# A change to a kernel

A Trainium2 kernel in raw Bass. Each change is traced through the code before it is run; then its result is given, and at the end why.

## The inputs

The reference program's inputs, by name, type and shape:

~~~text
x: float32 [1, 1024, 128]
ctx_1024: float32 [1, 6404, 128]
mask_1x1xSxS2_ik1: int32 [1, 1, 1024, 6404]
L0_attn_W_in: float32 [128, 4096]
L0_attn_b_in: float32 [4096]
L0_attn_W_out: float32 [1024, 128]
L0_attn_b_out: float32 [128]
L0_ffn_router_W: float32 [128, 8]
L0_ffn_router_b: float32 [8]
L0_ffn_W1: float32 [8, 128, 512]
L0_ffn_b1: float32 [8, 512]
L0_ffn_W2: float32 [8, 512, 128]
L0_ffn_b2: float32 [8, 128]
L1_attn_Wq: float32 [128, 1024]
L1_attn_Wk: float32 [128, 512]
L1_attn_Wv: float32 [128, 512]
L1_attn_Wo: float32 [1024, 128]
L1_xattn_Wv: float32 [8, 8]
L1_xattn_Wk: float32 [8, 8]
L1_xattn_Wq: float32 [8, 8]
L1_xattn_Wo: float32 [128, 128]
L1_xattn_bo: float32 [128]
L1_ffn_ln1_w: float32 [128]
L1_ffn_ln1_b: float32 [128]
L1_ffn_w_qkv: float32 [128, 384]
L1_ffn_w_proj: float32 [128, 128]
L1_ffn_ln2_w: float32 [128]
L1_ffn_ln2_b: float32 [128]
L1_ffn_gate_w: float32 [128, 8]
L1_ffn_gate_b: float32 [8]
L1_ffn_w1: float32 [8, 128, 512]
L1_ffn_w2: float32 [8, 512, 128]
~~~

## The kernel

This version passes the check below. Parts that the changes do not touch are left out, as marked.

~~~python
from contextlib import ExitStack, nullcontext
import numpy as np
import concourse.bass as bass
from concourse import mybir
from concourse.alu_op_type import AluOpType as ALU
F32 = mybir.dt.float32
BF16 = mybir.dt.bfloat16
I32 = mybir.dt.int32
ACT = mybir.ActivationFunctionType
AX = mybir.AxisListType
P = 128
T = 1024
HALF = 512
NT = T // P
KEYS = 6404
NC = -(-KEYS // P)
KPAD = NC * P
HEADS = 16
GROUPS = HEADS // 4
PAIRS = HEADS // 2
D0 = 64
D1 = 32
D8 = 8
EXPERTS = 8
FF = 512
# ... lines 26 to 35 left out
    def sem(self, name):
        self.sems.append(self.nc.alloc_semaphore(f"{self.stage}_{name}"))
        return self.sems[-1]
    def sb(self, name, shape, dt=F32):
        return self.ctx.enter_context(self.nc.sbuf_tensor(f"{self.stage}_{name}", shape, dt))
# ... lines 41 to 47 left out
    def __init__(self, eng, sem, base=0):
        self.eng, self.sem, self.base, self.n = eng, sem, base, 0
# ... lines 50 to 54 left out
def half(ap, h):
    return ap[:, h * HALF:(h + 1) * HALF]
def distance_attention(nc, PS, x, w, Y):
    PIECE = NT // 2
    BODIES = PAIRS + 2
    LAST = PAIRS - 1
# ... lines 61 to 70 left out
    with ExitStack() as ctx:
# ... lines 72 to 78 left out
        rows = n.sb("rows", [P, 2])
        Q = n.sb("Q", [P, T])
        K = n.sb("K", [P, T])
        sq = n.sb("sq", [P, 2, T])
        V = n.sb("V", [P, 3, NT, P])
        G = n.sb("G", [P, 3, T])
        D = n.sb("D", [P, 2, 2, NT, T])
# ... lines 86 to 91 left out
        onesb = n.sb("onesb", [P, P], BF16)
        eps = n.sb("eps", [P, 1])
        rec = n.sb("rec", [P, T])
        H = n.sb("H", [P, T])
        s_const, s_set = n.sem("const"), n.sem("set")
        s_w = [n.sem("w0"), n.sem("w1")]
        s_made, s_taken = n.sem("made"), n.sem("taken")
        s_sq, s_q2, s_dve = n.sem("sq"), n.sem("q2"), n.sem("dve")
        s_root, s_log, s_exp = n.sem("root"), n.sem("log"), n.sem("exp")
        s_sum, s_rl, s_rec, s_gr = n.sem("sum"), n.sem("rl"), n.sem("rec"), n.sem("gr")
        s_add, s_pv, s_h, s_proj = n.sem("add"), n.sem("pv"), n.sem("h"), n.sem("proj")
        def slot(b, k):
            return 2 * (TURN[b, k] % 2)
        def flat(t):
            return t.rearrange("q a b -> q (a b)")
# ... lines 107 to 356 left out
def layer_norm(nc, PS, name, onesd, resid, to, Y=None, bias=None, keep=None, also=None, scale=None, shift=None):
    with ExitStack() as ctx:
# ... lines 359 to 364 left out
        s_set, s_z, s_mean, s_d, s_sq, s_var, s_ln, s_r, s_m, s_out = (
            n.sem(k) for k in ("set", "z", "mean", "d", "sq", "var", "ln", "r", "m", "out"))
        free = [b for b in range(8) if Y is None or b not in (Y, Y + 1)]
# ... lines 368 to 417 left out
def context_mlp(nc, PS, x, w, Y, cross):
    RING = 3
# ... lines 420 to 423 left out
    with ExitStack() as ctx:
        n = Names(nc, ctx, "mlp")
        C = n.sb("C", [P, 2, RING, 2 * P])
        A = n.sb("A", [P, RING, T])
        W = n.sb("W", [P, 2 * P])
# ... lines 429 to 437 left out
        s_mask, s_looked, s_dve = n.sem("mask"), n.sem("looked"), n.sem("dve")
        s_w, s_c = n.sem("w"), [n.sem("c0"), n.sem("c1")]
# ... lines 440 to 451 left out
        def flat(t):
            return t.rearrange("q a b -> q (a b)")
        with nc.Block() as block:
# ... lines 455 to 463 left out
            def _(pe):
# ... lines 465 to 488 left out
                def step(i, b):
                    first = isinstance(i, int)
# ... lines 491 to 515 left out
            def _(dve):
# ... lines 517 to 527 left out
                def look(t):
                    dve.wait_ge(s_mask, 64 * t + 16)
                    dve.scalar_tensor_tensor(differ[:, :], M[:, :], 0.0, hidden0[:, :], ALU.is_equal, ALU.not_equal,
                                             accum_out=counts[:, bass.ds(t, 1)]).then_inc(s_looked, 1)
                    dve.wait_ge(s_looked, t + 1)
# ... lines 533 to 584 left out
def routed_mlp(nc, PS, name, x, ident, w, func, weighted, early=None):
    Y = (4, 6)
    with ExitStack() as ctx:
        n = Names(nc, ctx, name)
        W = n.sb("W", [P, 2, 2 * FF])
        A = n.sb("A", [P, 2, T])
# ... lines 591 to 599 left out
        E = n.sb("E", [P, NT, EXPERTS])
# ... lines 601 to 603 left out
        s_small, s_w = n.sem("small"), [n.sem("w0"), n.sem("w1")]
        s_logits, s_dve, s_e, s_gates, s_gt, s_gtc = (n.sem(k) for k in ("logits", "dve", "e", "gates", "gt", "gtc"))
        s_h, s_a, s_y, s_comb = (n.sem(k) for k in ("h", "a", "y", "comb"))
        def flat(t):
            return t.rearrange("q a b -> q (a b)")
        with nc.Block() as block:
# ... lines 610 to 670 left out
            def _(act):
# ... lines 672 to 674 left out
                if weighted:
                    act.wait_ge(s_dve, 4)
                    act.activation(flat(E), flat(E), ACT.Exp).then_inc(s_e, 1)
                act.wait_ge(s_small, 16)
                def activate(e, f):
# ... lines 680 to 682 left out
                    if weighted:
                        act.activation(A[:, f % 2, :], of, func, bias=bias1[:, bass.ds(e * FC + f, 1)]).then_inc(s_a, 1)
                    else:
                        act.activation(A[:, f % 2, :], of, func).then_inc(s_a, 1)
# ... lines 687 to 690 left out
            def _(dve):
# ... lines 692 to 710 left out
                gates = dve.tensor_tensor(G[:, :, :], L[:, :, :], top[:, :, :].to_broadcast(all8), ALU.is_equal)
                if weighted:
                    own.up(gates)
                    dve.wait_ge(s_e, 1)
# ... lines 715 to 719 left out
                    gates = dve.tensor_tensor(G[:, :, :], G[:, :, :], top[:, :, :].to_broadcast(all8), ALU.mult)
# ... lines 721 to 733 left out
                if weighted:
                    dve.wait_ge(s_gt, 1)
                    dve.tensor_copy(GT[:, :], flat(PS[0:EXPERTS, 2:4, :])).then_inc(s_gtc, 1)
# ... lines 737 to 739 left out
class Arena:
    def __init__(self, tile):
        self.tile, self.at = tile, 0
    def take(self, shape, dt=F32):
        words = int(np.prod(shape)) // (2 if dt == BF16 else 1)
        of = self.tile[:, self.at:self.at + words]
        self.at += words
        if dt == BF16:
            of = of.bitcast(BF16)
        if len(shape) == 2:
            of = of.rearrange("q (a b) -> q a b", b=shape[1])
        elif len(shape) == 3:
            of = of.rearrange("q (a b c) -> q a b c", b=shape[1], c=shape[2])
        return of
ARENA = 18944
class RotaryTiles:
    def __init__(self, nc, ctx, a, arena, wo2):
        n = Names(nc, ctx, "rotpre")
        self.a = a
        self.W = arena.take([2 * GROUPS, 2 * P])
        self.C = arena.take([2 * GROUPS, 2, T])
        self.wv = arena.take([HALF])
# ... lines 762 to 764 left out
    def early(self, eng):
        a = self.a
        eng.dma_start(self.W[:, :, :], a["rot_w"].rearrange("o p f -> p o f")).then_inc(self.s_in, 16)
        eng.dma_start(self.wv[:, :], a["rot_wv"]).then_inc(self.s_in, 16)
        eng.dma_start(self.wo2[:, :, :], a["rot_wo"]).then_inc(self.s_in, 16)
        for o in range(2 * GROUPS):
            eng.dma_start(self.C[:, o, :, :], a["rot_tables"][o]).then_inc(self.s_in, 16)
def rotary_operands(nc, PS, name, x, pre, Q, K, Qb, Kb, V, wo):
# ... lines 773 to 779 stand in the diff
            return t.rearrange("q a b -> q (a b)")
        def result(o):
            return (Q if o < GROUPS else K)[:, o % GROUPS, :]
        def low(o):
            return (Qb if o < GROUPS else Kb)[:, o % GROUPS, :]
        with nc.Block() as block:
            @block.tensor
            def _(pe):
                pe.wait_ge(pre.s_in, pre.LOADED)
                for i, o in enumerate(ORDER):
                    for eo in range(2):
                        if i:
                            pe.wait_ge(s_ta, 2 * i - 1 + eo)
                        for h in range(2):
                            last = pe.matmul(PS[:, 2 * eo + h, :], pre.W[:, o, eo * P:(eo + 1) * P], half(x, h),
# ... lines 795 to 798 left out
                    pe.matmul(PS[:, 4 + i % 4, :], x[:, i * P:(i + 1) * P], pre.wv[:, :], start=True, stop=True
                              ).then_inc(s_prod, 1)
            @block.vector
            def _(dve):
# ... lines 803 to 815 stand in the diff
                    if i == NT - 2:
                        act.wait_ge(s_wo, 1)
                    act.wait_ge(s_prod, i + 1)
                    act.activation(V[:, i, :], PS[:, 4 + i % 4, :], ACT.Copy).then_inc(s_vals, 1)
                    act.wait_ge(s_sum, i + 1)
                    act.activation(low(o), result(o), ACT.Copy).then_inc(s_cast, 1)
            @block.gpsimd
# ... lines 823 to 834 stand in the diff
        with nc.Block() as block:
# ... lines 836 to 842 stand in the diff
            def _(pool):
                pool.memset(vst.rearrange("q a b c -> q (a b c)"), 1.0).then_inc(s_set, 1)
# ... lines 845 to 853 stand in the diff
                                     W[:, 2 * P:3 * P], start=True, stop=True, skip_group_check=True)
                last.then_inc(s_v, 1)
            @block.scalar
            def _(act):
                act.wait_ge(s_qk, 1)
# ... lines 859 to 912 stand in the diff
                def _(sp):
# ... lines 914 to 951 stand in the diff
                        last = pe.matmul(PS[32 * r:32 * r + 32, PV, :], stationary(c, ps // 2, r), E[:, at % NE, r, :],
                                         start=(c == 0), stop=(c == NT - 1), skip_group_check=True)
                    last.then_inc(s_pv, 1)
                def sums(ps, k):
                    if k == 0 and ps:
# ... lines 957 to 963 stand in the diff
                    for i, e in enumerate(of):
                        for r in range(4):
                            last = pe.matmul(PS[32 * r:32 * r + 32, SUM, :], ones[:, :], e[:, r, :], start=(k == 0),
                                             stop=(k == 3 and i == len(of) - 1), skip_group_check=True)
                    last.then_inc(s_on, 1)
                def spread(ps):
                    pe.wait_ge(s_o, ps + 1)
                    if ps:
                        pe.wait_ge(s_rl, ps)
# ... lines 973 to 1007 stand in the diff
                values(LAST, NT - 1)
                if pairs:
                    sums(LAST, 3)
                else:
                    spread(LAST)
# ... lines 1013 to 1015 left out
            def _(act):
                if early is not None:
                    early.early_scalar(act)
                nc.scalar.preload_act_table_set("natural_log_exp_and_others")
                def copy(ps):
# ... lines 1021 to 1023 left out
                    act.activation(O[:, ps % 2, :], PS[:, PV, :], ACT.Copy).then_inc(s_o, 1)
                def inverse(ps):
                    act.wait_ge(s_on, 4 * (ps + 1) if pairs else ps + 1)
                    if ps:
                        act.wait_ge(s_h, ps)
                    act.activation(rec[:, :], PS[:, SUM, :], ACT.Ln).then_inc(s_rl, 1)
                    act.wait_ge(s_rl, ps + 1)
# ... lines 1031 to 1042 stand in the diff
                        inverse(ps - 1)
                copy(LAST)
# ... lines 1045 to 1051 stand in the diff
                    pool.tensor_tensor(H[:, ps // 2, ps % 2 * HALF:(ps % 2 + 1) * HALF], O[:, ps % 2, :], rec[:, :], ALU.mult
                                       ).then_inc(s_h, 1)
                for ps in range(PASSES):
# ... lines 1055 to 1061 stand in the diff
                                               flat(E[:, (at + 1) % NE, :, :]), ALU.add).then_inc(s_add, 1)
                        if k == 1 and ps:
                            product(ps - 1)
            @block.vector
# ... lines 1066 to 1086 stand in the diff
                    own.done()
                    own.up(dve.tensor_copy(part_of(1), mr[:, 1, :, :]))
                    own.done()
# ... lines 1090 to 1103 stand in the diff
                dve.wait_ge(s_y, 2)
CROSS_SCALE = 1.0 / float(np.sqrt(np.float32(P)))
CROSS_BLOCKS = [(0, 0), (0, 1), (1, 0), (1, 1), (0, 2), (2, 0)]
CROSS_ROWS = len(CROSS_BLOCKS) * D8
ROWS = CROSS_ROWS + 4
class CrossTiles:
    def __init__(self, nc, ctx, a, cross, arena):
        n = Names(nc, ctx, "crpre")
        self.a, self.cross, self.arena = a, cross, arena
        self.K = arena.take([4, KPAD], BF16)
        self.wq = arena.take([P])
        self.wq8 = arena.take([PAIRS * P])
        self.kh8 = arena.take([PAIRS * P])
        self.heads = arena.take([HEADS])
        self.rows = arena.take([4])[:, 0:3]
        self.sel = arena.take([P])
        self.wo = arena.take([GROUPS * P])
        self.wout = arena.take([P])
        self.s_w, self.s_later = n.sem("w"), n.sem("later")
        self.s_k = [n.sem("k0"), n.sem("k1")]
    def rows_of(self, eng, s, g):
        n = len(CROSS_BLOCKS)
        for b, (_, j) in enumerate(CROSS_BLOCKS):
            to = 64 * s + b
            of = self.cross["k"][j, g * 32:(g + 1) * 32, :].rearrange("(u s i) t -> s i u t", s=2, i=D8)
            eng.dma_start(self.K[to:to + n * (D8 - 1) + 1:n, 2 * (g % 2):2 * (g % 2) + 2, :], of[s]
                          ).then_inc(self.s_k[g % 2], 16)
    def keys(self, sp, g):
        for s in range(2):
            self.rows_of(sp, s, g)
    def weights(self, eng, s_w, *loads):
        for to, of in loads:
            eng.dma_start(to, of).then_inc(s_w, 16)
# ... lines 1137 to 1142 left out
    def aux(self, eng, g):
        at = 2 * (g % 2)
        for s in range(2):
            to = 64 * s + CROSS_ROWS
            eng.dma_start(self.K[to:to + 4, at:at + 2, :], self.cross["kaux"].unsqueeze(1).to_broadcast([4, 2, KPAD])
                          ).then_inc(self.s_k[g % 2], 16)
# ... lines 1149 to 1155 left out
def cross_main(nc, PS, name, x, cross, tiles, On, qf, flag):
    PASSES = 2 * GROUPS
    BLOCKS = 4 * NC
    UNITS = BLOCKS // 3
    STEPS = NC // 3
    NE = 6
    assert BLOCKS % 3 == 0 and NC % 3 == 0 and UNITS == 4 * STEPS
    bad = cross["bad"]
    V = cross["V"]
    K = tiles.K
    X = {}
    for ps in range(PASSES):
# ... lines 1168 to 1170 left out
        return sum(1 for q, _ in X if q <= ps)
# ... lines 1172 to 1175 left out
    def spare(ps):
        return 6 + (ps + 1) % 2
    with ExitStack() as ctx:
        n = Names(nc, ctx, name)
        Q = n.sb("Q", [P, PAIRS, T], BF16)
        E = n.sb("E", [P, NE, 3, HALF])
        vst = n.sb("vst", [P, 3, 3, 4, 32])
        qa = n.sb("qa", [P, T])
        kh = n.sb("kh", [P, HEADS])
# ... lines 1185 to 1190 left out
        O = n.sb("O", [P, 2, HALF])
        rec = n.sb("rec", [P, HALF])
        s_set, s_kh = n.sem("set"), n.sem("kh")
        s_qn, s_qa, s_qf, s_piece, s_q = (n.sem(k) for k in ("qn", "qa", "qf", "piece", "q"))
        s_s, s_e, s_v, s_pv = (n.sem(k) for k in ("s", "e", "v", "pv"))
        s_xp, s_xc, s_o, s_on, s_y, s_dve = (n.sem(k) for k in ("xp", "xc", "o", "on", "y", "dve"))
        def flat(t):
            return t.rearrange("q a b -> q (a b)")
        with nc.Block() as block:
            @block.gpsimd
            def _(pool):
                pool.memset(vst.rearrange("q a b c e -> q (a b c e)"), 1.0).then_inc(s_set, 1)
                pool.memset(one[:, :], 1.0).then_inc(s_set, 1)
# ... lines 1204 to 1313 left out
            def _(act):
# ... lines 1315 to 1317 left out
                for at in range(PASSES * UNITS):
# ... lines 1319 to 1322 left out
                    act.activation(flat(E[:, at % NE, :, :]), flat(PS[:, 3 * (at % 2):3 * (at % 2) + 3, :]), ACT.Exp,
                                   scale=CROSS_SCALE).then_inc(s_e, 1)
# ... lines 1325 to 1405 left out
def cross_general(nc, PS, name, w, V, pre, qf, wide, ident, flag):
# ... lines 1407 to 1409 left out
    with ExitStack() as ctx:
        n = Names(nc, ctx, name)
        Q = n.sb("Q", [P, 4, T], BF16)
        K = pre.K
        E, ET = (t[:, 0:2 * W3].rearrange("q (b f) -> q b f", b=2) for t in (pre.wq8, pre.kh8))
        left, HT = wide[:, 0:2, :], wide[:, 2, :]
        out = wide[:, 3, :].rearrange("q (t f) -> q t f", f=P)
        parts = pre.arena.take([3, T], BF16)
        mask = n.sb("mask", [P, KEYS], I32)
        bias = n.sb("bias", [P, KPAD])
        S = n.sb("S", [P, KPAD])
        ones = n.sb("ones", [P, D8])
        top = n.sb("top", [P, 1])
        rec = n.sb("rec", [P, 1])
        s_set, s_ld, s_mask = n.sem("set"), n.sem("ld"), n.sem("mask")
        s_bias = n.sem("bias")
        s_s, s_add = n.sem("s"), n.sem("add")
        s_top, s_sub = n.sem("top"), n.sem("sub")
        s_e, s_t, s_tc = n.sem("e"), n.sem("t"), n.sem("tc")
        s_pv = n.sem("pv")
        s_rec = n.sem("rec")
# ... lines 1431 to 1438 left out
        def tiles(eng, body, before=None):
# ... lines 1440 to 1445 left out
        with nc.Block() as block:
            @block.sync
            def _(sp):
              with when(sp, flag, 0):
# ... lines 1450 to 1460 left out
                def masks(g, t):
# ... lines 1462 to 1465 left out
            def _(pe):
              with when(pe, flag, 0):
                pe.sem_inc(s_pv, 2)
                pe.sem_inc(s_t, 2)
                def tile(g, t):
                    pe.wait_ge(s_ld, g * loads + loads)
                    for j in range(4):
# ... lines 1473 to 1480 left out
                        def weigh(i, b):
# ... lines 1482 to 1487 left out
                            first = isinstance(i, int)
# ... lines 1489 to 1506 left out
            def _(act):
              with when(act, flag, 0):
                act.sem_inc(s_e, 2)
                def tile(g, t):
                    for j in range(4):
# ... lines 1512 to 1514 left out
                        def exponentials(i, b):
                            act.wait_ge(s_t, u * STEPS + i + 1)
                            act.activation(E[:, b, :], S[:, bass.ds(i * W3, W3)], ACT.Exp, scale=CROSS_SCALE).then_inc(s_e, 1)
# ... lines 1518 to 1520 left out
            def _(dve):
              with when(dve, flag, 0):
# ... lines 1523 to 1526 left out
                dve.memset(Q.rearrange("q a b -> q (a b)"), 0.0).then_inc(s_set, 1)
                dve.memset(K.rearrange("q a b -> q (a b)"), 0.0).then_inc(s_set, 1)
                dve.memset(ones[:, :], 1.0).then_inc(s_set, 1)
                dve.memset(bias[:, KEYS:KPAD], PADDED).then_inc(s_set, 1)
                dve.wait_ge(s_set, 4)
                dve.tensor_copy(parts[:, 0, :], qf[:, :]).then_inc(s_part, 1)
                for r in range(2):
                    dve.wait_ge(s_part, 2 * r + 1)
                    of = qf[:, :] if r == 0 else left[:, 0, :]
                    dve.tensor_tensor(left[:, r, :], of, parts[:, r, :], ALU.subtract).then_inc(s_part, 1)
                    dve.wait_ge(s_part, 2 * r + 2)
                    dve.tensor_copy(parts[:, r + 1, :], left[:, r, :]).then_inc(s_part, 1)
                def tile(g, t):
                    dve.wait_ge(s_mask, (g * NT + t) * 16 + 16)
                    dve.tensor_scalar(bias[:, 0:KEYS], mask[:, :], 0, MASKED, ALU.is_equal, ALU.mult).then_inc(s_bias, 1)
                    dve.wait_ge(s_bias, g * NT + t + 2)
                    for j in range(4):
                        u = (g * NT + t) * 4 + j
                        dve.wait_ge(s_e, u * STEPS + 2)
                        def add(i, b):
                            at = bass.ds(i * W3, W3)
                            dve.wait_ge(s_s, u * STEPS + i + 1)
                            dve.tensor_tensor(S[:, at], PS[:, b, 0:W3], bias[:, at], ALU.add).then_inc(s_add, 1)
                        steps(dve, add)
                        dve.wait_ge(s_add, u * STEPS + STEPS + 2)
                        dve.tensor_reduce(top[:, :], S[:, :], AX.X, ALU.max).then_inc(s_top, 1)
                        dve.wait_ge(s_top, u + 1)
                        dve.tensor_scalar(S[:, :], S[:, :], top[:, 0:1], None, ALU.subtract).then_inc(s_sub, 1)
# ... lines 1555 to 1561 left out
                        dve.reciprocal(rec[:, :], PS[:, 7, 0:1]).then_inc(s_rec, 1)
                        dve.wait_ge(s_rec, u + 1)
                        dve.tensor_scalar(out[:, bass.ds(t, 1), bass.ds(g * 32 + j * D8, D8)].rearrange("q a b -> q (a b)"),
                                          PS[:, 6, 0:D8], rec[:, 0:1], None, ALU.mult).then_inc(s_o, 1)
# ... lines 1566 to 1569 left out
def cross_attention(nc, PS, x, a, cross, tiles, On, ident):
    with ExitStack() as ctx:
        n = Names(nc, ctx, "cross")
        flag = n.sb("flag", [1, 1], I32)
        qf = tiles.arena.take([T])
        w = {"mask": a["mask"], "k": cross["k"], "q": nc.dram_tensor("cross_q", (3, P, T), BF16).ap()}
        cross_main(nc, PS, "crat", x, cross, tiles, On, qf, flag)
        cross_general(nc, PS, "crgen", w, cross["V"], tiles, qf, On, ident, flag)
def last_block(nc, PS, x, a, onesd, ident, identb, cols):
    with ExitStack() as ctx:
        n = Names(nc, ctx, "last")
        normed = n.sb("normed", [P, T])
        xa = n.sb("xa", [P, T])
        xxa = n.sb("xxa", [P, T])
        layer_norm(nc, PS, "lastn1", onesd, x, normed, scale=cols[:, 2:3], shift=cols[:, 3:4])
        with ExitStack() as inner:
            m = Names(nc, inner, "lastat")
            Q = m.sb("Q", [P, 1, T])
            K = m.sb("K", [P, GROUPS, T])
            Qb = m.sb("Qb", [P, 1, T], BF16)
            Kb = m.sb("Kb", [P, GROUPS, T], BF16)
            vst = m.sb("vst", [P, NT, HEADS, 32])
# ... lines 1592 to 1601 stand in the diff
def decoder(nc, a, out):
    with ExitStack() as ctx:
        n = Names(nc, ctx, "all")
        PS = ctx.enter_context(nc.psum_tensor("banks", [P, 8, HALF], F32))
        x = n.sb("x", [P, T])
        onesd = n.sb("onesd", [P, P])
        ident = n.sb("ident", [P, P])
        identb = n.sb("identb", [P, P], BF16)
        cols = n.sb("cols", [P, 8])
        s_in, s_mem, s_out = n.sem("in"), n.sem("mem"), n.sem("stored")
        with nc.Block() as block:
            @block.sync
            def _(sp):
                sp.dma_start(x[:, :], a["xT"]).then_inc(s_in, 16)
                sp.dma_start(ident[:, :], a["ident"]).then_inc(s_in, 16)
                sp.dma_start(identb[:, :], a["identb"]).then_inc(s_in, 16)
# ... lines 1618 to 1630 left out
        with ExitStack() as mid:
            m = Names(nc, mid, "mid")
            wide = m.sb("wide", [P, GROUPS, T])
            wo = m.sb("wo", [P, HALF])
            arena = m.sb("arena", [P, ARENA])
            tiles = CrossTiles(nc, mid, a, cross, Arena(arena))
            with ExitStack() as inner:
                r = Names(nc, inner, "rot")
                K = r.sb("K", [P, GROUPS, T])
                Qb = r.sb("Qb", [P, GROUPS, T], BF16)
                Kb = r.sb("Kb", [P, GROUPS, T], BF16)
                V = r.sb("V", [P, NT, HALF])
                pre = RotaryTiles(nc, inner, a, Arena(arena), V[:, NT - 2:NT, :])
# ... lines 1644 to 1648 left out
                ES = tiles.K[:, 2:4, :].rearrange("q a t -> q (a t)").bitcast(F32)[:, 0:8 * HALF]
                tiled_attention(nc, PS, "rotat", lambda g: wide[:, g, :], lambda g: K[:, g, :], lambda g: Qb[:, g, :],
                                lambda g: Kb[:, g, :],
                                lambda c, g, r: V[:, c, g * P + 32 * r:g * P + 32 * r + 32], 0.5, wo, wide, identb,
                                early=tiles, ES=ES.rearrange("q (a b c) -> q a b c", b=4, c=HALF), spare=tail)
# ... lines 1654 to 1669 left out
    return np.concatenate([c.transpose(0, 2, 1), c], axis=2)
def _experts(w1, w2):
    w2 = w2.reshape(EXPERTS, FC, P, P).transpose(0, 2, 1, 3).reshape(EXPERTS, P, FF)
    return np.concatenate([w1, w2], axis=2)
# ... lines 1674 to 1686 left out
def _rotary(wq, wk, wv, wo):
    cos, sin = _angles(2 * HALF)
    weights = [np.stack([wq[:, 0::2], wq[:, 1::2]])]
# ... lines 1690 to 1694 left out
    weights = np.stack(weights).reshape(2, 2, P, GROUPS, P).transpose(0, 3, 2, 1, 4).reshape(2 * GROUPS, P, 2 * P)
    tables = np.stack(tables).astype(np.float32).reshape(2, 2, GROUPS, P, T).transpose(0, 2, 3, 1, 4)
    wo = wo.reshape(GROUPS, P, 2, P).transpose(1, 2, 0, 3).reshape(P, 2, HALF)
    return {"rot_w": weights, "rot_tables": tables.reshape(2 * GROUPS, P, 2, T), "rot_wv": wv, "rot_wo": wo}
def _cross(wk, wv, wq, wo):
# ... lines 1700 to 1703 left out
    rows = np.zeros((2, D0, 3), np.float32)
    sel = np.zeros((4, 32, 4, 32), np.float32)
    wo4 = np.zeros((4, 32, GROUPS, P), np.float32)
    for h in range(HEADS):
        at = slice(h * D8, (h + 1) * D8)
# ... lines 1709 to 1718 left out
        sel[j, D8, j] = 1.0
# ... lines 1720 to 1722 left out
def _aux():
    bf16 = mybir.dt.np(BF16)
    return {"qaux": np.repeat(np.array([[1], [0], [0], [0]]), T, axis=1).astype(bf16),
            "kaux": np.repeat(np.array([[0], [1], [1], [1]]), KPAD, axis=1).astype(bf16),
            "identb": np.eye(P).astype(bf16)}
def _layout(inputs):
    f = {k: np.asarray(v) for k, v in inputs.items()}
    W = f["L0_attn_W_in"].reshape(P, PAIRS, 2, 4, D0)
    wpair = np.concatenate([W[:, :, h, i] for i in range(4) for h in range(2)], axis=2).transpose(1, 0, 2)
    b = f["L0_attn_b_in"].reshape(HEADS, 4, D0)
    selq = np.zeros((2, D0, 2, 32), np.float32)
    selk = np.zeros((2, D0, 2), np.float32)
    drows = np.zeros((4, 32, 2), np.float32)
# ... lines 1736 to 1739 left out
    a = {
        "xT": f["x"][0].T,
        "ident": np.eye(P, dtype=np.float32),
# ... lines 1743 to 1755 left out
        "experts1": _experts(f["L1_ffn_w1"], f["L1_ffn_w2"]),
        **_rotary(f["L1_attn_Wq"], f["L1_attn_Wk"], f["L1_attn_Wv"], f["L1_attn_Wo"]),
        **_aux(),
        **_cross(f["L1_xattn_Wk"], f["L1_xattn_Wv"], f["L1_xattn_Wq"], f["L1_xattn_Wo"]),
# ... lines 1760 to 1771 stand in the diff
    from concourse.bass_utils import run_bass_kernel_spmd
    nc = bacc.Bacc("TRN2", target_bir_lowering=False, num_devices=1)
    arrays = {f"in_{k}": v for k, v in _layout(inputs).items()}
    aps = {k[3:]: nc.dram_tensor(k, v.shape, mybir.dt.from_np(v.dtype), kind="ExternalInput").ap() for k, v in arrays.items()}
# ... lines 1776 to 1779 left out
~~~

## The check

Each version is built for the chip and then run in the instruction-level simulator with its race detector on. The run must end, and the outputs must be finite and agree with the reference within bounds. A version can fail by a data race, a semaphore race, a deadlock, NaN or inf, wrong values, a read of memory that it has not written, or a refusal by the build. The simulator fills memory that was never written with NaN and refuses most reads of bytes that still belong to an earlier tile. The race detector takes semaphore waits and drains, with what follows from them, as order. Queue order serves between TensorE's matmuls and transposes, except in the row-tile case below; on another engine it does not order a compute instruction's write after an earlier compute instruction's read, whatever the distance. It also counts as data races, when nothing orders them, two engines on one PSUM bank and 32-partition quadrant, reads included; two matmuls from different row tiles of one tiling mode into one bank and quadrant; and two Pool instructions in which different Q7 cores both read or both write the same 16 partitions, the cores being counted from each operand's start partition. A wait on an engine's compute instruction covers its earlier compute instructions. Most reads of SBUF or PSUM bytes last written under another tensor's name are refused, padding included.

## Change 1, to the kernel above

~~~diff
--- before.py
+++ after.py
@@ -773,7 +773,7 @@
     ORDER = [o for g in range(GROUPS) for o in (g, GROUPS + g)]
     with ExitStack() as ctx:
         n = Names(nc, ctx, name)
-        A = n.sb("A", [P, 2, T])
+        A = n.sb("A", [P, 2, 2, T])
         s_eo, s_ta, s_sum = n.sem("eo"), n.sem("ta"), n.sem("sum")
         s_prod, s_vals, s_cast, s_wo = n.sem("prod"), n.sem("vals"), n.sem("cast"), n.sem("wo")
         def flat(t):
@@ -803,13 +803,11 @@
                 for i, o in enumerate(ORDER):
                     for eo in range(2):
                         dve.wait_ge(s_eo, 2 * i + eo + 1)
-                        if i:
-                            dve.wait_ge(s_sum, i)
-                        dve.tensor_tensor(A[:, eo, :], flat(PS[:, 2 * eo:2 * eo + 2, :]), pre.C[:, o, eo, :], ALU.mult
+                        if i >= 2:
+                            dve.wait_ge(s_sum, i - 1)
+                        dve.tensor_tensor(A[:, i % 2, eo, :], flat(PS[:, 2 * eo:2 * eo + 2, :]), pre.C[:, o, eo, :], ALU.mult
                                           ).then_inc(s_ta, 1)
-                    dve.wait_ge(s_ta, 2 * i + 2)
-                    dve.tensor_tensor(result(o), A[:, 0, :], A[:, 1, :], ALU.add).then_inc(s_sum, 1)
-                dve.wait_ge(s_sum, 2 * GROUPS)
+                dve.wait_ge(s_ta, 4 * GROUPS)
             @block.scalar
             def _(act):
                 for i, o in enumerate(ORDER):
@@ -823,12 +821,15 @@
             def _(pool):
                 pool.wait_ge(pre.s_in, pre.LOADED)
                 pool.tensor_tensor(wo[:, :], pre.wo2[:, 0, :], pre.wo2[:, 1, :], ALU.add).then_inc(s_wo, 1)
+                for i, o in enumerate(ORDER):
+                    pool.wait_ge(s_ta, 2 * i + 2)
+                    pool.tensor_tensor(result(o), A[:, i % 2, 0, :], A[:, i % 2, 1, :], ALU.add).then_inc(s_sum, 1)
+                pool.wait_ge(s_sum, 2 * GROUPS)
                 pool.wait_ge(s_wo, 1)
-def plain_operands(nc, PS, name, x, weights, Q, K, Qb, Kb, vst, wproj, sel):
+def plain_operands(nc, PS, name, x, weights, Q, K, Qb, Kb, vst, wproj, sel, rows):
     with ExitStack() as ctx:
         n = Names(nc, ctx, name)
         W = n.sb("W", [P, 3 * P])
-        masks = n.sb("masks", [P, GROUPS])
         s_w, s_set, s_qk, s_v, s_q, s_k, s_low, s_vals = (n.sem(t) for t in ("w", "set", "qk", "v", "q", "k", "low", "vals"))
         def flat(t):
             return t.rearrange("q a b -> q (a b)")
@@ -836,7 +837,7 @@
             @block.sync
             def _(sp):
                 sp.dma_start(W[:, :], weights["last_w"]).then_inc(s_w, 16)
-                sp.dma_start(masks[:, :], weights["last_masks"]).then_inc(s_w, 16)
+                sp.dma_start(rows[:, :, :], weights["last_rows"]).then_inc(s_w, 16)
                 sp.dma_start(wproj[:, :], weights["last_wo4"]).then_inc(s_w, 16)
                 sp.dma_start(sel[:, :], weights["cross_sel"]).then_inc(s_w, 16)
             @block.gpsimd
@@ -845,9 +846,9 @@
             @block.tensor
             def _(pe):
                 pe.wait_ge(s_w, 64)
-                for o in range(2):
+                for o, at in ((0, 0), (1, 2), (1, 6)):
                     for h in range(2):
-                        last = pe.matmul(PS[:, 2 * o + h, :], W[:, o * P:(o + 1) * P], half(x, h), start=True, stop=True)
+                        last = pe.matmul(PS[:, at + h, :], W[:, o * P:(o + 1) * P], half(x, h), start=True, stop=True)
                     last.then_inc(s_qk, 1)
                 for c in range(NT):
                     last = pe.matmul(PS[:, 4 + c // 4, (c % 4) * P:(c % 4 + 1) * P], x[:, c * P:(c + 1) * P],
@@ -859,54 +860,71 @@
                 act.activation(Q[:, 0, :], flat(PS[:, 0:2, :]), ACT.Copy).then_inc(s_q, 1)
                 act.wait_ge(s_q, 1)
                 act.activation(Qb[:, 0, :], Q[:, 0, :], ACT.Copy).then_inc(s_low, 1)
+                act.wait_ge(s_w, 64)
+                act.wait_ge(s_qk, 3)
                 for j in range(GROUPS):
-                    act.wait_ge(s_k, j + 1)
-                    act.activation(Kb[:, j, :], K[:, j, :], ACT.Copy).then_inc(s_low, 1)
+                    act.activation(Kb[:, j, :], flat(PS[:, 6:8, :]), ACT.Copy, scale=rows[:, 0, j:j + 1]).then_inc(s_low, 1)
                 act.wait_ge(s_low, GROUPS + 1)
             @block.vector
             def _(dve):
                 dve.wait_ge(s_w, 64)
                 dve.wait_ge(s_qk, 2)
                 for j in range(GROUPS):
-                    dve.tensor_scalar(K[:, j, :], flat(PS[:, 2:4, :]), masks[:, j:j + 1], None, ALU.mult).then_inc(s_k, 1)
+                    dve.tensor_scalar(K[:, j, :], flat(PS[:, 2:4, :]), rows[:, 0, j:j + 1], rows[:, 1, j:j + 1], ALU.mult, ALU.add
+                                      ).then_inc(s_k, 1)
                 dve.wait_ge(s_set, 1)
                 dve.wait_ge(s_v, 1)
                 of = PS[:, 4:6, :].rearrange("q a (b h e) -> q (a b) h e", h=HEADS, e=D8)
                 dve.tensor_copy(vst[:, :, :, 0:D8], of).then_inc(s_vals, 1)
                 dve.wait_ge(s_vals, 1)
                 dve.wait_ge(s_k, GROUPS)
-def tiled_attention(nc, PS, name, Qs, Ks, Qbs, Kbs, stationary, scale, wo, H, identb, sel=None, early=None, ES=None,
+def tiled_attention(nc, PS, name, Qs, Ks, Qbs, Kbs, stationary, scale, wo, H, ident, sel=None, rows=None, early=None, ES=None,
                     spare=None):
     PASSES = 2 * GROUPS
+    LAST = PASSES - 1
     NE = 4
-    UNITS = 4 * NT // 2
-    SPREAD = [3, 2, 3, 2, 3, 2, 1, 0]
-    AHEAD = [sum(SPREAD[:c]) for c in range(NT + 1)]
-    assert AHEAD[NT] == UNITS
-    LAST = PASSES - 1
+    LOOKS = 4 * GROUPS * 2
     pairs = sel is None
     S, MX, PV, SUM = 0, 4, 6, 7
+    def lag(ps):
+        return 0 if ps in (-1, 0, LAST) else 8 if ps == 1 else 4
+    def look_slot(ps, u):
+        return ps * (LOOKS + 1) + u - (u < lag(ps - 1))
+    def turn_slot(ps):
+        return (ps + 1) * (LOOKS + 1) - 1 + lag(ps)
+    SLOTS = turn_slot(LAST) + 1
+    def ahead(ps, c):
+        return min(5 * c if ps == 0 else 8 + LOOKS * ps + 4 * c, LOOKS * LAST)
+    def turned(ps):
+        return (ps - 1, NT - 1 if ps == 1 else NT - 2)
     with ExitStack() as ctx:
         n = Names(nc, ctx, name)
         E = n.sb("E", [P, NE, 4, HALF])
         ones = n.sb("ones", [P, 32])
-        onesb = n.sb("onesb", [P, P], BF16)
         mx = n.sb("mx", [P, 2, 4, 4])
         mr = n.sb("mr", [P, 2, 4, 4])
-        mb = n.sb("mb", [P, 4, P], BF16)
-        F = spare.take([2, HALF], BF16) if spare else n.sb("F", [P, 2, HALF], BF16)
-        O = spare.take([2, HALF]) if spare else n.sb("O", [P, 2, HALF])
-        rec = spare.take([HALF]) if spare else n.sb("rec", [P, HALF])
+        if pairs:
+            onesb = n.sb("onesb", [P, P], BF16)
+            mb = n.sb("mb", [P, 4, P], BF16)
+            F = spare.take([2, HALF], BF16)
+            O, rec = spare.take([2, HALF]), spare.take([HALF])
+        else:
+            mb = n.sb("mb", [P, GROUPS, 4, P])
+            F = n.sb("F", [P, 2, HALF])
+            O, rec = n.sb("O", [P, 2, HALF]), n.sb("rec", [P, HALF])
         s_set = n.sem("set")
-        s_mu, s_mt, s_mb, s_tm, s_f, s_dve = (n.sem(k) for k in ("mu", "mt", "mb", "tm", "f", "dve"))
+        s_mu, s_mt, s_mb, s_dve = (n.sem(k) for k in ("mu", "mt", "mb", "dve"))
         s_s, s_e, s_pv, s_add, s_on = (n.sem(k) for k in ("s", "e", "pv", "add", "on"))
         s_o, s_rl, s_rec, s_h, s_y = (n.sem(k) for k in ("o", "rl", "rec", "h", "y"))
         def flat(t):
             return t.rearrange("q a b -> q (a b)")
-        def unit(ps, u):
-            return u // 4, u // 2 % 2, u % 2
+        def unit(u):
+            return u // 8, u // 4 % 2, u % 4
         def part_of(k):
             return mb.rearrange("q t (r w) -> q t r w", w=32)[:, :, :, k]
+        def turned_bank(ps):
+            of = PS[:, MX + turn_slot(ps) % 2, :]
+            return of.bitcast(BF16)[:, 0:HALF] if pairs else of
         with nc.Block() as block:
             if early is not None:
                 @block.sync
@@ -914,38 +932,48 @@
                     early.early_sync(sp)
             @block.tensor
             def _(pe):
-                def look(ps, u):
-                    t, pp, kh = unit(ps, u)
-                    pe.wait_ge(s_mt, ps * UNITS + u)
-                    if u == 0 and ps:
-                        pe.wait_ge(s_f, ps)
+                def free(i):
+                    if i >= 2:
+                        pe.wait_ge(s_mt, i - 1)
+                    return MX + i % 2
+                def look(at):
+                    ps, u = at // LOOKS, at % LOOKS
+                    t, kh, r = unit(u)
+                    bank = free(look_slot(ps, u))
                     q = ps % 2 * HALF + t * P
-                    for s in range(2):
-                        r = 32 * (2 * pp + s)
-                        last = pe.matmul(PS[:, MX + s, :], Qbs(ps // 2)[r:r + 32, q:q + P],
-                                         Kbs(ps // 2)[r:r + 32, kh * HALF:(kh + 1) * HALF], start=True, stop=True)
-                    last.then_inc(s_mu, 1)
+                    pe.matmul(PS[:, bank, :], Qbs(ps // 2)[32 * r:32 * r + 32, q:q + P],
+                              Kbs(ps // 2)[32 * r:32 * r + 32, kh * HALF:(kh + 1) * HALF], start=True, stop=True
+                              ).then_inc(s_mu, 1)
                 def turn(ps):
                     pe.wait_ge(s_mb, ps + 1)
+                    free(turn_slot(ps))
                     for t in range(4):
-                        last = pe.transpose(PS[:, MX, :].bitcast(BF16)[:, t * P:(t + 1) * P], mb[:, t, :], identb[:, :])
-                    last.then_inc(s_tm, 1)
+                        of = mb[:, t, :] if pairs else mb[:, ps // 2, t, :]
+                        last = pe.transpose(turned_bank(ps)[:, t * P:(t + 1) * P], of, ident[:, :])
+                    last.then_inc(s_mu, 1)
                 def scores(ps, c):
                     g, at = ps // 2, ps * NT + c
-                    if at:
-                        pe.wait_ge(s_e, at)
+                    if c == 0 and not pairs:
+                        pe.wait_ge(s_mt, turn_slot(ps) + 1)
                     for r in range(4):
-                        pe.matmul(PS[:, S + r, :], Ks(g)[32 * r:32 * r + 32, c * P:(c + 1) * P],
-                                  half(Qs(g), ps % 2)[32 * r:32 * r + 32, :], start=True, stop=False)
-                    if c == 0:
-                        pe.wait_ge(s_f, ps + 1)
-                    for r in range(4):
-                        last = pe.matmul(PS[:, S + r, :], onesb[32 * r:32 * r + 3, :], F[32 * r:32 * r + 3, ps % 2, :],
-                                         start=False, stop=True)
-                    last.then_inc(s_s, 1)
+                        if at and r % 2 == 0:
+                            pe.wait_ge(s_e, 2 * at - 1 + r // 2)
+                        of = half(Qs(g), ps % 2) if pairs else F[:, ps % 2, :]
+                        last = pe.matmul(PS[:, S + r, :], Ks(g)[32 * r:32 * r + 32, c * P:(c + 1) * P],
+                                         of[32 * r:32 * r + 32, :], start=True, stop=not pairs)
+                        if not pairs and r % 2:
+                            last.then_inc(s_s, 1)
+                    if pairs:
+                        if c == 0:
+                            pe.wait_ge(s_mt, turn_slot(ps) + 1)
+                        for r in range(4):
+                            last = pe.matmul(PS[:, S + r, :], onesb[32 * r:32 * r + 3, :], F[32 * r:32 * r + 3, ps % 2, :],
+                                             start=False, stop=True)
+                            if r % 2:
+                                last.then_inc(s_s, 1)
                 def values(ps, c):
                     at = ps * NT + c
-                    pe.wait_ge(s_e, at + 1)
+                    pe.wait_ge(s_e, 2 * at + 2)
                     if c == 0 and ps:
                         pe.wait_ge(s_o, ps)
                     for r in range(4):
@@ -957,7 +985,7 @@
                         pe.wait_ge(s_rl, ps)
                     if ps == LAST and k == 3:
                         of = [E[:, (ps * NT + c) % NE, :, :] for c in (NT - 2, NT - 1)]
-                        pe.wait_ge(s_e, PASSES * NT)
+                        pe.wait_ge(s_e, 2 * PASSES * NT)
                     else:
                         of = [ES[:, (4 * ps + k) % 2, :, :]]
                         pe.wait_ge(s_add, 4 * ps + k + 1)
@@ -973,35 +1001,36 @@
                     pe.matmul(PS[:, SUM, :], sel[:, :], O[:, ps % 2, :], start=True, stop=True).then_inc(s_on, 1)
                 def project(h, g):
                     if h == 0 and g == 0:
-                        pe.wait_ge(s_f, PASSES)
+                        pe.wait_ge(s_mt, SLOTS)
                     pe.wait_ge(s_h, 2 * g + h + 1)
                     of = pe.matmul(PS[:, MX + h, :], wo[:, g * P:(g + 1) * P], H[:, g, h * HALF:(h + 1) * HALF],
                                    start=(g == 0), stop=(g == GROUPS - 1), skip_group_check=True)
                     if g == GROUPS - 1:
                         of.then_inc(s_y, 1)
-                pe.wait_ge(s_set, 3)
-                for u in range(UNITS):
-                    look(0, u)
+                pe.wait_ge(s_set, 3 if pairs else 2)
+                for at in range(LOOKS):
+                    look(at)
                 turn(0)
                 for ps in range(PASSES):
                     for c in range(NT):
                         scores(ps, c)
-                        units = range(AHEAD[c], AHEAD[c + 1]) if ps < LAST else range(0)
-                        for u in units[:(len(units) + 1) // 2]:
-                            look(ps + 1, u)
+                        first, end = LOOKS + ahead(ps, c), LOOKS + ahead(ps, c + 1)
+                        middle = (first + end + 1) // 2
+                        for at in range(first, middle):
+                            look(at)
                         if c:
                             values(ps, c - 1)
                         elif ps:
                             values(ps - 1, NT - 1)
-                        for u in units[(len(units) + 1) // 2:]:
-                            look(ps + 1, u)
+                        for at in range(middle, end):
+                            look(at)
                         if pairs and c == 1 and ps:
                             sums(ps - 1, 3)
                         if pairs and c % 2 and c >= 3:
                             sums(ps, (c - 3) // 2)
                         if not pairs and c == 2 and ps:
                             spread(ps - 1)
-                        if c == NT - 1 and ps < LAST:
+                        if ps < LAST and (ps, c) == turned(ps + 1):
                             turn(ps + 1)
                         if ps == LAST and c >= 4:
                             project(0, c - 4)
@@ -1031,12 +1060,14 @@
                     act.activation(rec[:, :], rec[:, :], ACT.Exp, scale=-1.0).then_inc(s_rec, 1)
                 for at in range(PASSES * NT):
                     ps, c = at // NT, at % NT
-                    act.wait_ge(s_s, at + 1)
                     if at >= NE:
                         act.wait_ge(s_pv, at - NE + 1)
                         if pairs:
                             act.wait_ge(s_add, (at - NE) // 2 + 1)
-                    act.activation(flat(E[:, at % NE, :, :]), flat(PS[:, S:S + 4, :]), ACT.Exp, scale=scale).then_inc(s_e, 1)
+                    for i in range(2):
+                        act.wait_ge(s_s, 2 * at + i + 1)
+                        act.activation(flat(E[:, at % NE, 2 * i:2 * i + 2, :]), flat(PS[:, S + 2 * i:S + 2 * i + 2, :]), ACT.Exp,
+                                       scale=scale).then_inc(s_e, 1)
                     if ps and c == 0:
                         copy(ps - 1)
                     if ps and c == 2:
@@ -1045,7 +1076,8 @@
                 inverse(LAST)
             @block.gpsimd
             def _(pool):
-                pool.memset(mb.rearrange("q t w -> q (t w)"), 0.0).then_inc(s_set, 1)
+                of = mb.rearrange("q t w -> q (t w)") if pairs else mb.rearrange("q j t w -> q (j t w)")
+                pool.memset(of, 0.0).then_inc(s_set, 1)
                 def product(ps):
                     pool.wait_ge(s_rec, ps + 1)
                     pool.wait_ge(s_o, ps + 1)
@@ -1055,7 +1087,7 @@
                     for k in range(4):
                         if pairs and not (ps == LAST and k == 3):
                             at = ps * NT + 2 * k
-                            pool.wait_ge(s_e, at + 2)
+                            pool.wait_ge(s_e, 2 * (at + 2))
                             if 4 * ps + k >= 2:
                                 pool.wait_ge(s_on, 4 * ps + k - 1)
                             pool.tensor_tensor(flat(ES[:, (4 * ps + k) % 2, :, :]), flat(E[:, at % NE, :, :]),
@@ -1066,21 +1098,25 @@
             def _(dve):
                 own = Count(dve, s_dve)
                 dve.memset(ones[:, :], 1.0).then_inc(s_set, 1)
-                dve.memset(onesb[:, :], 1.0).then_inc(s_set, 1)
-                dve.wait_ge(s_set, 3)
+                if pairs:
+                    dve.memset(onesb[:, :], 1.0).then_inc(s_set, 1)
+                dve.wait_ge(s_set, 3 if pairs else 2)
                 def reduce(ps, u):
-                    t, pp, kh = unit(ps, u)
-                    dve.wait_ge(s_mu, ps * UNITS + u + 1)
-                    for s in range(2):
-                        r = 2 * pp + s
-                        last = dve.tensor_reduce(mx[:, kh, t, r:r + 1], PS[:, MX + s, :], AX.X, ALU.max)
-                    last.then_inc(s_mt, 1)
-                def parts(ps):
-                    dve.wait_ge(s_mt, (ps + 1) * UNITS)
+                    t, kh, r = unit(u)
+                    i = look_slot(ps, u)
+                    dve.wait_ge(s_mu, i + 1)
+                    dve.tensor_reduce(mx[:, kh, t, r:r + 1], PS[:, MX + i % 2, :], AX.X, ALU.max).then_inc(s_mt, 1)
+                def maxima(ps):
+                    i = look_slot(ps, LOOKS - 1)
+                    dve.wait_ge(s_mt, i + 1)
                     own.up(dve.tensor_tensor(mr[:, 0, :, :], mx[:, 0, :, :], mx[:, 1, :, :], ALU.max))
                     own.done()
                     if ps:
-                        dve.wait_ge(s_tm, ps)
+                        dve.wait_ge(s_mu, turn_slot(ps - 1) + 1)
+                    if not pairs:
+                        of = mb[:, ps // 2, :, :].rearrange("q t (r w) -> q t r w", w=32)[:, :, :, D8 * ((ps // 2 + 1) % GROUPS)]
+                        dve.tensor_scalar(of, mr[:, 0, :, :], -1.0, None, ALU.mult).then_inc(s_mb, 1)
+                        return
                     own.up(dve.tensor_scalar(part_of(0), mr[:, 0, :, :], -1.0, None, ALU.mult))
                     own.done()
                     own.up(dve.scalar_tensor_tensor(mr[:, 1, :, :], mr[:, 0, :, :], -1.0, part_of(0), ALU.mult, ALU.subtract))
@@ -1090,14 +1126,22 @@
                     own.up(dve.tensor_tensor(mr[:, 0, :, :], mr[:, 1, :, :], part_of(1), ALU.subtract))
                     own.done()
                     dve.tensor_copy(part_of(2), mr[:, 0, :, :]).then_inc(s_mb, 1)
-                    dve.wait_ge(s_tm, ps + 1)
+                def rows_of(ps):
+                    dve.wait_ge(s_mu, turn_slot(ps) + 1)
                     if ps >= 2:
-                        dve.wait_ge(s_s, NT * (ps - 1))
-                    dve.tensor_copy(F[:, ps % 2, :], PS[:, MX, :].bitcast(BF16)[:, 0:HALF]).then_inc(s_f, 1)
+                        dve.wait_ge(s_s, 2 * NT * (ps - 1))
+                    if pairs:
+                        dve.tensor_copy(F[:, ps % 2, :], turned_bank(ps)).then_inc(s_mt, 1)
+                    else:
+                        dve.scalar_tensor_tensor(F[:, ps % 2, :], half(Qs(0), ps % 2), rows[:, 2, ps // 2:ps // 2 + 1],
+                                                 turned_bank(ps), ALU.mult, ALU.add).then_inc(s_mt, 1)
                 for ps in range(PASSES):
-                    for u in range(UNITS):
+                    for u in range(lag(ps - 1), LOOKS):
                         reduce(ps, u)
-                    parts(ps)
+                    maxima(ps)
+                    for u in range(lag(ps)):
+                        reduce(ps + 1, u)
+                    rows_of(ps)
                 dve.wait_ge(s_rec, PASSES)
                 dve.wait_ge(s_o, PASSES)
                 dve.tensor_tensor(H[:, LAST // 2, HALF:T], O[:, LAST % 2, :], rec[:, :], ALU.mult).then_inc(s_h, 1)
@@ -1592,10 +1636,11 @@
             H = m.sb("H", [P, GROUPS, T])
             wproj = m.sb("wproj", [P, HALF])
             sel = m.sb("sel", [P, P])
-            plain_operands(nc, PS, "lastop", normed, a, Q, K, Qb, Kb, vst, wproj, sel)
+            rows = m.sb("rows", [P, 3, GROUPS])
+            plain_operands(nc, PS, "lastop", normed, a, Q, K, Qb, Kb, vst, wproj, sel, rows)
             tiled_attention(nc, PS, "lastat", lambda g: Q[:, 0, :], lambda g: K[:, g, :], lambda g: Qb[:, 0, :],
                             lambda g: Kb[:, g, :], lambda c, g, r: vst[:, c, 4 * r + g, :], 1.0 / float(np.sqrt(D8)), wproj, H,
-                            identb, sel=sel)
+                            ident, sel=sel, rows=rows)
         layer_norm(nc, PS, "lastn2", onesd, x, normed, Y=4, keep=xa, also=(xxa, x), scale=cols[:, 4:5], shift=cols[:, 5:6])
         routed_mlp(nc, PS, "moe1", normed, ident, {"small": a["small1"], "experts": a["experts1"]}, ACT.Gelu_apprx_tanh, False)
         layer_norm(nc, PS, "ln6", onesd, xxa, x, Y=0)
@@ -1760,12 +1805,15 @@
         "mask": f["mask_1x1xSxS2_ik1"][0, 0],
         "last_w": f["L1_ffn_w_qkv"],
         "last_wo4": f["L1_ffn_w_proj"].reshape(4, GROUPS, D8, P),
-        "last_masks": np.arange(P)[:, None] // D8 % GROUPS == np.arange(GROUPS),
+        "last_rows": np.zeros((P, 3, GROUPS), np.float32),
     }
     wo4 = np.zeros((4, 32, GROUPS, P), np.float32)
     wo4[:, 0:D8] = a["last_wo4"].transpose(0, 2, 1, 3)
     a["last_wo4"] = wo4.reshape(P, GROUPS * P)
-    a["last_masks"] = a["last_masks"].astype(np.float32)
+    for j in range(GROUPS):
+        a["last_rows"][:, 0, j] = np.arange(P) // D8 % GROUPS == j
+        a["last_rows"][:, 1, j] = np.arange(P) % 32 == D8 * ((j + 1) % GROUPS)
+        a["last_rows"][:, 2, j] = np.arange(P) % 32 != D8 * ((j + 1) % GROUPS)
     return {k: np.ascontiguousarray(v) for k, v in a.items()}
 def kernel(**inputs):
     import concourse.bacc as bacc
~~~

### Trace

1. Hunks in order.
- `rotary_operands`: A grows to [P, 2, 2, T], indexed by `i % 2`; DVE keeps only the multiplies, and the adds (`s_sum`) move to Pool.
- `plain_operands`: `masks` becomes `rows` [P, 3, 4], filled by DMA; a third pair of matmuls goes to banks 6, 7; ACT makes Kb from PSUM; K gains an added row.
- `tiled_attention`: one look per slot in banks 4 and 5, `s_mu` and `s_mt` counted per slot, `s_s` and `s_e` doubled, new turn timing. Without pairs: fp32 `mb` per group, fp32 F holding the query plus the maximum.
- `last_block` and `_layout`: `rows`, `ident` and `last_rows`.

2. Rotary: can DVE overwrite an A half that Pool still reads? DVE trip i waits `s_sum >= i - 1`. For i=2 that is 1, so Pool's add 0 on A[:, 0] is complete. For i=7 it is 6, so add 5 on A[:, 1] is complete. Pool's add i waits `s_ta >= 2i + 2`, both products of trip i; at i=7 that is 16, the total. PE's wait `2 * i - 1 + eo` still names the product of trip i-1 in that bank pair. ACT's cast waits `s_sum >= i + 1`, now met by Pool alone. Pool operands are all SBUF, at partition 0 with 128 partitions, so each core keeps its own 16.

3. Does the wait cycle close on itself? Pool does the `wo` sum first, needing only DMAs; ACT's `s_wo` wait at i=6 follows from it. DVE needs the add of i-2, Pool the products of i. No cycle.
Space: A adds 8 KiB. In this phase wide, wo, arena, K, Qb, Kb and V make 143,360 bytes, the visible outer tiles about 5.4 KB, and A 16,384: some 165 KB against roughly 208 KiB. There is wide room.

4. `plain_operands`: `s_w` still gets four DMAs, 64. PE writes banks 0-1, 2-3, 6-7 (`s_qk` 1, 2, 3), then 4-5. ACT reads 0-1 after 1 and 6-7 after 3; DVE reads 2-3 after 2 and 4-5 after `s_v`. No two engines share a bank unordered. ACT waits `s_w` 64 before using `rows[:, 0, j:j + 1]` as scale; the Trainium skill gives a per-partition pointer scale as an ordinary ACTIVATE operand. DVE's two pointer scalars are both fp32, so they share one dtype, which that engine requires.

5. Slots. LOOKS is 32; lag is 0 for ps 0, 8 for 1, 4 for 2..6, 0 for 7. `look_slot(0, u)` is 0..31, turn 0 is 32, looks of ps 1 are 33..64, looks of ps 2 with u<8 are 65..72, turn 1 is 73, the rest of ps 2 is 74..97, looks of ps 3 with u<4 are 98..101, turn 2 is 102. At the end, looks of ps 7 are 230..233 and, after turn 6 at 234, 235..262; turn 7 is 263, SLOTS 264.
Does PE issue in that order? Pass 0 issues looks 32..71, five per c, then `turn(1)` at c=7: exactly eight of ps 2 come first. Pass 1 starts at 32+40=72; at c=6 the end is 32+68=100, so four looks of ps 3 precede `turn(2)`. Pass 5, c=6: end 228, four looks of ps 7 precede `turn(6)`. Pass 6: `ahead(6, 6)` is 224, the cap, so looks up to 255 are out before `turn(7)`. The order agrees.

6. Does DVE consume in slot order? It runs `reduce(ps, u)` from lag(ps-1), `maxima`, `reduce(ps + 1, u)` for u<lag(ps), then `rows_of(ps)`. For ps=1: 33..64, 65..72, 73; for ps=2: 74..97, 98..101, 102. Every slot gives one `s_mt`. Thus `free(i)` with `s_mt >= i - 1` means slot i-2, the last user of that bank, was consumed. That also orders looks of different row tiles in one bank, because the reduce waited for the earlier matmul.

7. Deadlock? `turn(1)` waits `s_mb` 2, from `maxima(1)`, which needs slots up to 64 and `s_mu` 33. Slot 67 waits `s_mt` 66, the reduce of slot 65, which follows `maxima(1)`; that waits on nothing later in PE's queue. Slot 75 waits `s_mt` 74, that is `rows_of(1)`, which needs only turn 1. `rows_of(2)` waits `s_s` 16, all of pass 0, while PE is in pass 1. `scores(7, 0)` waits 264, available after turn 7 in pass 6. No cycle.

8. Can a write on DVE overtake its earlier reads? `mx` is read in the first maximum, closed by `own.done()` before the lagged reduces. `mr[:, 0]` is read last by the op that increments `s_mb`; the next `maxima` comes after `rows_of`'s wait on `s_mu >= turn_slot(ps) + 1`, and that turn waited on `s_mb >= ps + 1`. So the reader has completed. `mb` is rewritten only after the previous turn. F[ps % 2] waits `2 * NT * (ps - 1)`: at ps=2, 16; at ps=7, 96, the scores through pass 5.

9. Split scores. For trip `at`, r=0 waits `s_e >= 2 * at - 1`, the exponent of banks 0-1 of at-1; r=2 waits 2*at, banks 2-3. ACT waits 2*at+1 and 2*at+2, set by r=1 and r=3, and a wait on r=1 covers r=0. With pairs the increments sit on the closing matmuls. Values use 2*at+2, Pool 2*(at+2), the last sums 128. E reuse still waits on `s_pv` and `s_add` before both halves. All agree.

10. Arithmetic without pairs. K row p of group j is masked, plus 1 where p%32 is 8*((j+1)%4), outside head j's eight rows. F there is 0*Q plus the transposed `mb`, which is -max, other columns being zero from the memset (`s_set` 2: mb and ones). Elsewhere F is Q, and K is zero outside the head. The product is q.k - max, scaled in Exp. Does mb carry stale columns? It has a plane per group, and both passes of a group rewrite the same column. The transpose is fp32 in, fp32 `ident`, fp32 out, 512 columns filling one bank. `scalar_tensor_tensor` takes one PSUM tensor only. Kb lacks the extra row, so looks see plain q.k.

11. Leftovers: `onesb`, `part_of` and the bf16 F are used only under `pairs`; `spare` is passed there. `project` waits `s_mt` SLOTS before banks 4 and 5. The head of `copy` is left out; the hunks leave it alone, and what it waits on is not shown.

12. Nothing found stays open. The riskiest new access is the reuse of banks 4 and 5 by single looks and turns of differing row tiles; `pe.wait_ge(s_mt, i - 1)`, with DVE consuming in slot order, closes it. The forecast is a pass, with the pointer scale on a Copy activation as the small remaining doubt.

Verdict before the run: it passes the check (chance of passing: 88 in 100).

### Result

The version passed the check. It also gave the right result on a Trainium2 chip.

## Why change 1 passed

A near version failed with a data race:

~~~text
PsumBankConflict: PSUM bank conflict (core 0): Activation READ(banks) and the earlier DVE READ(banks) both use PSUM bank 2, partitions 0-31, and nothing orders them: the earlier instruction is DVE instruction #1136 and engine Activation is only synchronized with DVE instructions through #1132.
[cut]
~~~

From that version to this one:

~~~diff
--- before.py
+++ after.py
@@ -847,7 +847,7 @@
             def _(pe):
                 pe.wait_ge(s_w, 64)
-                for o in range(2):
+                for o, at in ((0, 0), (1, 2), (1, 6)):
                     for h in range(2):
-                        last = pe.matmul(PS[:, 2 * o + h, :], W[:, o * P:(o + 1) * P], half(x, h), start=True, stop=True)
+                        last = pe.matmul(PS[:, at + h, :], W[:, o * P:(o + 1) * P], half(x, h), start=True, stop=True)
                     last.then_inc(s_qk, 1)
                 for c in range(NT):
@@ -862,7 +862,7 @@
                 act.activation(Qb[:, 0, :], Q[:, 0, :], ACT.Copy).then_inc(s_low, 1)
                 act.wait_ge(s_w, 64)
-                act.wait_ge(s_qk, 2)
+                act.wait_ge(s_qk, 3)
                 for j in range(GROUPS):
-                    act.activation(Kb[:, j, :], flat(PS[:, 2:4, :]), ACT.Copy, scale=rows[:, 0, j:j + 1]).then_inc(s_low, 1)
+                    act.activation(Kb[:, j, :], flat(PS[:, 6:8, :]), ACT.Copy, scale=rows[:, 0, j:j + 1]).then_inc(s_low, 1)
                 act.wait_ge(s_low, GROUPS + 1)
             @block.vector
~~~

The place that could most easily break is the K projection in `plain_operands`. Before the change ACT cast `K[:, j, :]` from SBUF after `s_k`, so DVE alone read the K product in PSUM. Now ACT makes `Kb` directly from PSUM while DVE makes `K`, and no semaphore orders the two loops.

The line that keeps this right is `for o, at in ((0, 0), (1, 2), (1, 6)):`. It computes the K product twice, in banks 2-3 and again in banks 6-7. DVE waits for `s_qk` 2 and reads `PS[:, 2:4, :]`; ACT waits for `s_qk` 3 and reads `PS[:, 6:8, :]`. Each wait follows the matmuls that wrote those banks, and the value matmuls use 4 and 5.

The near version had ACT read `PS[:, 2:4, :]` after `s_qk` 2, the same wait and banks as DVE. The message reports an unordered Activation read and DVE read on bank 2, partitions 0-31. It does not print the two lines, but the diff points to this pair: it changes only ACT's bank and wait and adds the product that fills the new banks, and with that the conflict is gone.

The rule stands in the check and the message: reads by two engines on one bank and quadrant count. The Trainium skill's PSUM page reports the same collision measured on trn2. The near version on a chip: not run.

The trace in hindsight. The forecast was right. Step 4 decided it: it gave PE's banks as 0-1, 2-3, 6-7, then 4-5, tied each reader to its `s_qk` value, and closed with "No two engines share a bank unordered", which is what the near version broke. Step 12 ranked banks 4 and 5 as riskier; the near version shows banks 2-3 to be a real trap as well.

Recounted: slots 65 to 72, 73 and 263, the look bounds 72, 100, 228 and 255, the waits 96, 128 and 264, and 143,360 bytes all agree. The runs settle the doubt about a pointer scale on a Copy activation. Step 11 noted that the head of `copy` is left out and rested nothing on it.

To carry over: when a second engine starts to read a matmul result straight from PSUM, check whether the first reader's bank and quadrant are shared with no wait between the two; reads by two engines collide too, so each needs its own bank or quadrant, or an order.
